# A change to a kernel

A Trainium2 kernel in raw Bass. Each change is traced through the code before it is run; then its result is given, and at the end why.

## The inputs

From the reference program:

~~~python
kernel_name = 'mk_seq_postln_d1_jaxref_r4_aea2b0'
~~~

The reference program's inputs, by name, type and shape:

~~~text
L0_attn_x: float32 [8, 512, 256]
L0_attn_w_down_q: float32 [128, 256]
L0_attn_w_down_kv: float32 [128, 256]
L0_attn_w_up_q: float32 [1024, 128]
L0_attn_w_up_k: float32 [1024, 128]
L0_attn_w_up_v: float32 [1024, 128]
L0_attn_w_out: float32 [256, 1024]
L0_attn_ln_scale: float32 [256]
L0_attn_ln_bias: float32 [256]
L0_ffn_w1_w: float32 [1024, 256]
L0_ffn_w1_s: float32 [1024]
L0_ffn_w2_w: float32 [1024, 256]
L0_ffn_w2_s: float32 [1024]
L0_ffn_h1_w: float32 [1024, 1024]
L0_ffn_h1_s: float32 [1024]
L0_ffn_h2_w: float32 [1024, 1024]
L0_ffn_h2_s: float32 [1024]
L0_ffn_w3_w: float32 [256, 1024]
L0_ffn_w3_s: float32 [256]
~~~

## The kernel

This version passes the check below. Parts that the changes do not touch are left out, as marked.

~~~python
from contextlib import ExitStack
import numpy as np
import concourse.bass as bass
from concourse import mybir
F32 = mybir.dt.float32
F32R = mybir.dt.float32r
I32 = mybir.dt.int32
ACT = mybir.ActivationFunctionType
ALU = mybir.AluOpType
AX = mybir.AxisListType
P = 128
NB, S, D = 8, 512, 256
H, DH = 16, 64
L = 128
F = 1024
TT = S // P
DT = D // P
FT = F // P
NG, GH = 4, 4
HP = H // 2
EPS = 1e-5
RSQRT_MAGIC = 1597463007.0
NEWTON = 3
LN_STEPS = 2 * TT + 2 + 4 * NEWTON + TT
PROLOGUE = ([("hT", 0), ("hT", 1), ("c", 0), ("c", 1)] + [("v", t, 0) for t in range(TT)]
            + [("qk", w, e, g) for g in range(2) for w in range(2) for e in range(2)])
PER_SEQ = {"hT": DT, "c": 2, "v": 2 * TT, "qk": 4 * NG, "rb": HP, "ot": DT, "ob": TT // 2}
def nth(b, key):
    what = key[0]
    at = {"v": lambda t, half: TT * half + t, "qk": lambda w, e, g: 4 * g + 2 * w + e}.get(what, lambda i: i)(*key[1:])
    return PER_SEQ[what] * b + (at + 1)
def qk(w, g):
    return [("qk", w, 0, g), ("qk", w, 1, g)]
SCHED = [
    ([], [("rb", 7)], [("oh", 0, 0), ("oh", 0, 1)]),
    ([("oh", 0, 2)], [("ot", 0)], [("oh", 1, 0), ("oh", 1, 1)]),
    ([("oh", 1, 2), ("ot", 1)], [("rb", 0)], []),
    ([], [("ob", 0)], [("ob", 1)]),
    (qk(0, 2), [("rb", 1)], []),
    (qk(1, 2), [("v", 0, 1)], [("v", 1, 1)]),
    ([("v", 2, 1)], [("rb", 2)], [("v", 3, 1)]),
    (qk(0, 3), [], []),
    (qk(1, 3), [("rb", 3)], [("hT", 0)]),
    ([("hT", 1)], [("c", 0)], [("c", 1)]),
    ([], [("rb", 4)], [("v", 0, 0)]),
    (qk(0, 0), [("v", 1, 0)], []),
    (qk(1, 0), [("rb", 5)], [("v", 2, 0)]),
    ([("v", 3, 0)], [], []),
    (qk(0, 1), [("rb", 6)], []),
    (qk(1, 1), [], []),
]
STEP = {
    "pe": "S0 T0 T1 m0 S1 V0 T2 m1 V1 T3 V2 m2 V3",
    "act": "C H0 H1 m0 E0 H2 m1 H3 E1 m2 R",
    "dve": "W X0 L0 l L1 I m0 l X1 L2 l m1 L3 l m2",
    "pool": "A R",
}
NPLACE = 3
OT = 4
LN_PIECE = 3
LN1_STEP, LN2_STEP = 5, 4
LN1_STEP, LN2_STEP = 1, 4
LN2_STORE, XR_LOAD = 7, 8
OF_PREV = [("rb", 7)] + [("oh", d, i) if i < 3 else ("ot", d) for d in range(2) for i in range(4)] + [("ob", 0), ("ob", 1)]
OF_NEXT = PROLOGUE
LAST_USE = [key for places in SCHED for place in places for key in place][-1]
SLOTS = 2 * GH
QK_READS = 4
WF_AT, WF_COLS = [], 0
for _cols in (DT * F, DT * F, FT * F, FT * F, FT * D):
    WF_AT.append((WF_COLS, _cols))
    WF_COLS += _cols
LO_MASK = 0xFFF
CHECKS = 8
CHUNK = WF_COLS // (NB * CHECKS)
NBK, NWH = 4, 4
BACK = TT // 2
def build(nc, x, w_dn, w_upq, w_upk, w_upv, w_o, ln_sb, rope, wf, s1, s2, sh1, sh2, s3, out):
    x1_dram = nc.dram_tensor("x1_dram", (NB, P, TT * D), F32, kind="Internal").ap()
    ident_sem = nc.alloc_semaphore("ident_built")
    with ExitStack() as keep:
        ident = keep.enter_context(nc.sbuf_tensor("ident", [P, P], F32))
        low_bits = keep.enter_context(nc.sbuf_tensor("low_bits", [P, CHUNK], I32))
        attention(nc, x, w_dn, w_upq, w_upk, w_upv, w_o, ln_sb, rope, x1_dram, ident, ident_sem, wf, low_bits)
        ffn(nc, x1_dram, wf, s1, s2, sh1, sh2, s3, out, ident, low_bits)
def layernorm(nc, dve, rows, dst, stats, mv, ve, y, t, chain, base):
    n = [0]
    wait_for = [0]
    def link(op, *args, last=False):
        if wait_for[0]:
            dve.wait_ge(chain, base + wait_for[0])
            wait_for[0] = 0
        op(*args).then_inc(chain, 1)
        n[0] += 1
        if last:
            wait_for[0] = n[0]
# ... lines 97 to 106 left out
    for _ in range(NEWTON):
# ... lines 108 to 114 left out
def all_of(steps):
    for _ in steps:
        pass
def attention(nc, x, w_dn, w_upq, w_upk, w_upv, w_o, ln_sb, rope, x1_dram, ident, ident_built, wf, low_bits):
    with ExitStack() as ctx:
        def sb(name, shape, dt=F32):
            return ctx.enter_context(nc.sbuf_tensor(name, shape, dt))
        def psum(name, shape):
            return ctx.enter_context(nc.psum_tensor(name, shape, F32))
        def sem(name):
            return ctx.enter_context(nc.semaphore(name))
        wdn = sb("wdn", [P, DT, 2 * L])
        wqk_hi = sb("wqk_hi", [P, 2, H * DH], F32R)
        wqk_lo = sb("wqk_lo", [P, 2, H * DH], F32R)
        wv_hi = sb("wv_hi", [P, H * DH], F32R)
        wv_lo = sb("wv_lo", [P, H * DH], F32R)
        wo = sb("wo", [P, HP, D])
        lnsb = sb("lnsb", [P, 2, DT])
        cs = sb("cs", [P, 2, S])
        xn = sb("xn", [P, TT, D])
        xr = sb("xr", [P, TT, D])
        c_hi = sb("c_hi", [P, 2, S], F32R)
        c_lo = sb("c_lo", [P, 2, S], F32R)
        rq = sb("rq", [P, 2, S])
        rm = sb("rm", [P, 3, S])
        hl = sb("hl", [P, 2, 2, S], F32R)
        q_st = sb("q_st", [P, SLOTS, S], F32R)
        k_st = sb("k_st", [P, SLOTS, 2, S], F32R)
        v_st = sb("v_st", [P, TT, H, 2 * DH], F32R)
        ex = sb("ex", [P, 2, TT, S])
        pt_hi = sb("pt_hi", [P, 2, S], F32R)
        pt_lo = sb("pt_lo", [P, 2, S], F32R)
        ua = sb("ua", [P, S])
        ub = sb("ub", [P, S])
        at = sb("at", [P, HP, S])
        negmax = sb("negmax", [P, 2, TT])
        rsum = sb("rsum", [P, H, TT])
        rinv = sb("rinv", [P, H, TT])
        rinv_b = sb("rinv_b", [P, TT, 2, DH])
        ln_t = [sb(f"ln_{n}", s) for n, s in (("st", [P, TT, 6]), ("mv", [P, TT, 2]), ("ve", [P, TT]),
                                              ("y", [P, TT]), ("t", [P, TT]))]
        hT = sb("hT", [P, DT, S])
        chunk = sb("chunk", [P, CHUNK], I32)
        raw = at
        ps_s = psum("ps_s", [P, TT, S])
        ps_t = psum("ps_t", [P, 2, S])
        ps_v = psum("ps_v", [P, S])
        ps_m = psum("ps_m", [P, S])
        w_loaded = sem("w_loaded")
        up_loaded = [sem(f"up{i}_loaded") for i in range(3)]
        w_hi_done = sem("w_hi_done")
        w_lo_done = sem("w_lo_done")
        xn_loaded = sem("xn_loaded")
        xr_loaded = sem("xr_loaded")
        ln1_chain = sem("ln1_chain")
        ln2_chain = sem("ln2_chain")
        x1_stored = sem("x1_stored")
        ready = {what: sem(f"{what}_ready") for what in PER_SEQ}
        done = {what: sem(f"{what}_done") for what in PER_SEQ}
        c_hi_done = sem("c_hi_done")
        v_hi_done = sem("v_hi_done")
        rope_mul = sem("rope_mul")
        rope_add = sem("rope_add")
        rope_hi = sem("rope_hi")
        rope_lo = sem("rope_lo")
        parked = sem("parked")
        placed = [[sem(f"placed_{n}{s}") for s in range(2)] for n in "qk"]
        s_ready = sem("s_ready")
        max_done = sem("max_done")
        exp_done = sem("exp_done")
        t_ready = sem("t_ready")
        pt_hi_done = sem("pt_hi_done")
        pt_lo_done = sem("pt_lo_done")
        pv_done = sem("pv_done")
        pv_copied = sem("pv_copied")
        u_summed = sem("u_summed")
        rinv_done = sem("rinv_done")
        rinv_b_done = sem("rinv_b_done")
        chunk_loaded = sem("chunk_loaded")
        chunk_seen = sem("chunk_seen")
        park = [[nc.dram_tensor(f"park_{n}{i}", (P, 4 * S), F32, kind="Internal").ap() for i in range(2)] for n in "qk"]
        x_v = x.rearrange("b (t p) d -> b p t d", p=P)
        wf_chunks = wf.rearrange("p (c n) -> c p n", n=CHUNK).bitcast(I32)
        x1_v = x1_dram.rearrange("b p (t d) -> b p t d", t=TT)
        def seqs(eng, body, prologue, epilogue):
            prologue()
            body(0, first=True)
            with eng.Fori(1, NB - 1) as b:
                body(b)
            body(NB - 1, last=True)
            epilogue()
        def keys(h, place, first, last):
            for key in SCHED[h][place]:
                of = -1 if key in OF_PREV else 1 if key in OF_NEXT else 0
                if not (first and of < 0) and not (last and of > 0):
                    yield key, of
        block = ctx.enter_context(nc.Block())
        @block.sync
        def _(sp):
            def moves(b, w, g):
                sp.wait_ge(rope_lo, 2 * NG * b + (2 * g + w + 1))
                spot = park[w][g % 2]
                sp.dma_start(spot, hl[:].rearrange("p e a s -> p (e a s)").bitcast(F32)).then_inc(parked, 16)
                sp.wait_ge(parked, 32 * NG * b + 16 * (2 * g + w + 1))
                s0 = GH * (g % 2)
                blocks = spot.rearrange("(j r) (e a s) -> a e r j s", j=GH, a=2, e=2)
                both = spot.rearrange("(j r) (e z) -> e r j z", j=GH, e=2)
                for half in range(2):
                    for e in range(2):
                        r0 = 64 * half + 32 * e
                        if w == 0:
                            sp.dma_start(q_st[r0:r0 + 32, s0:s0 + GH, :].bitcast(F32),
                                         blocks[half, e]).then_inc(placed[w][g % 2], 16)
                        else:
                            sp.dma_start(k_st[r0:r0 + 32, s0:s0 + GH].rearrange("r j a s -> r j (a s)").bitcast(F32),
                                         both[e]).then_inc(placed[w][g % 2], 16)
            def load_xn(b):
                sp.dma_start(xn[:], x_v[b]).then_inc(xn_loaded, 16)
            def load_xr(b):
                sp.dma_start(xr[:], x_v[b]).then_inc(xr_loaded, 16)
            def prologue():
                sp.dma_start(xn[:], x_v[0]).then_inc(xn_loaded, 16)
                sp.dma_start(lnsb[:], ln_sb).then_inc(w_loaded, 16)
                sp.dma_start(wdn[:], w_dn.rearrange("(k p) n -> p k n", p=P)).then_inc(w_loaded, 16)
                for i, w in enumerate((w_upq, w_upk, w_upv)):
                    sp.dma_start(raw[:, 2 * i:2 * i + 2, :], w.rearrange("p (a s) -> p a s", s=S)).then_inc(up_loaded[i], 16)
                sp.dma_start(cs[:], rope).then_inc(w_loaded, 16)
                sp.dma_start(wo[:], w_o.rearrange("(k p) n -> p k n", p=P)).then_inc(w_loaded, 16)
                load_xr(0)
                sp.wait_ge(done["hT"], DT)
                load_xn(1)
                for g in range(2):
                    for w in range(2):
                        moves(0, w, g)
            def store_x1(b):
                sp.wait_ge(ln2_chain, LN_STEPS * (b + 1))
                sp.dma_start(x1_v[b], xr[:]).then_inc(x1_stored, 16)
            def body(b, first=False, last=False):
                for h in range(H):
                    if h % (H // CHECKS) == 0:
                        i = h // (H // CHECKS)
                        sp.wait_ge(chunk_seen, CHECKS * b + (i + 1))
                        sp.dma_start(chunk[:], wf_chunks[CHECKS * b + i]).then_inc(chunk_loaded, 16)
                    if h == 0 and not last and not first:
                        sp.wait_ge(done["hT"], DT * b + DT)
                        load_xn(b + 1)
                    if h == LN2_STORE and not first:
                        store_x1(b - 1)
                    if h == XR_LOAD and not first:
                        sp.wait_ge(x1_stored, 16 * b)
                        load_xr(b)
                    for place in range(NPLACE):
                        for key, of in keys(h, place, first, last):
                            if key[0] == "qk" and key[2] == 1:
                                moves(b + of, key[1], key[3])
            def epilogue():
                store_x1(NB - 1)
                sp.wait_ge(x1_stored, 16 * NB)
            seqs(sp, body, prologue, epilogue)
        @block.tensor
        def _(pe):
            before = [None]
            def misc(b, key):
                what = key[0]
                if what in ("oh", "ot"):
                    d = key[1]
                    i = OT - 1 if what == "ot" else key[2]
                    if what == "oh" and i == 0:
                        pe.wait_ge(done[before[0][1][0]], nth(*before[0]))
                        pe.wait_ge(done["rb"], HP * b + HP)
                    for p in range(HP // OT * i, HP // OT * (i + 1)):
                        ins = nc.tensor.matmul(ps_m[:], wo[:, p, d * P:(d + 1) * P], at[:, p, :],
# ... lines 287 to 291 left out
                if before[0]:
                    pe.wait_ge(done[before[0][1][0]], nth(*before[0]))
                before[0] = (b, key)
                what = key[0]
# ... lines 296 to 299 left out
                elif what == "c":
                    pe.wait_ge(done["hT"], DT * b + DT)
                    for k in range(DT):
                        ins = nc.tensor.matmul(ps_m[:], wdn[:, k, key[1] * L:(key[1] + 1) * L], hT[:, k, :],
                                               start=k == 0, stop=k == DT - 1)
                elif what == "v":
                    pe.wait_ge(done["c"], 2 * b + 2)
                    t, half = key[1], key[2]
                    lhs = (c_hi, c_hi, c_lo)
# ... lines 309 to 312 left out
                elif what == "qk":
                    pe.wait_ge(done["c"], 2 * b + 2)
                    w, e, g = key[1:]
                    col = (2 * g + e) * P
# ... lines 317 to 327 left out
                elif what == "ob":
                    pe.wait_ge(done["ot"], DT * b + DT)
                    for i in range(2):
                        t = 2 * key[1] + i
# ... lines 332 to 335 left out
            def scores(b, h, pair):
                slot, g = h % SLOTS, h // GH
                if pair == 0 and h % GH == 0:
                    for w in range(2):
                        pe.wait_ge(placed[w][g % 2], 16 * QK_READS * (NG // 2 * b + (g // 2 + 1)))
                if h > 0:
                    pe.wait_ge(exp_done, TT * H * b + TT * (h - 1) + 2 * pair + 2)
# ... lines 343 to 350 left out
            def transposes(b, h, kt):
                n = TT * h + kt
                if kt == 0:
                    pe.wait_ge(exp_done, TT * H * b + TT * (h + 1))
                if n >= 2:
                    pe.wait_ge(pt_lo_done, TT * H * b + n - 1)
                for t in range(TT):
                    ins = nc.tensor.transpose(ps_t[:, kt % 2, t * P:(t + 1) * P], ex[:, h % 2, t, kt * P:(kt + 1) * P], ident[:])
                ins.then_inc(t_ready, 1)
            def values(b, h, kt):
                if kt == 0:
                    pe.wait_ge(pv_copied, H * b + h)
                    if h == 0:
                        pe.wait_ge(done["v"], 2 * TT * b + TT)
                    if h == H // 2:
                        pe.wait_ge(done["v"], 2 * TT * b + 2 * TT)
                pe.wait_ge(pt_lo_done, TT * H * b + TT * h + kt + 1)
                nc.tensor.matmul(ps_v[:], v_st[:, kt, h, :], pt_hi[:, kt % 2, :], start=kt == 0, stop=False)
                nc.tensor.matmul(ps_v[:], v_st[:, kt, h, :], pt_lo[:, kt % 2, :], start=False,
                                 stop=kt == TT - 1).then_inc(pv_done, 1)
            def prologue():
                pe.wait_ge(ident_built, 2)
                pe.wait_ge(w_loaded, 64)
                pe.wait_ge(w_lo_done, 3)
                for key in PROLOGUE:
                    misc(0, key)
                scores(0, 0, 0)
                scores(0, 0, 1)
            def body(b, first=False, last=False):
                if not first:
                    before[0] = (b, LAST_USE)
                def place(h, i):
                    for key, of in keys(h, i, first, last):
                        misc(b + of, key)
                def next_scores(h, pair):
                    if h + 1 < H:
                        scores(b, h + 1, pair)
                    elif not last:
                        scores(b + 1, 0, pair)
                for h in range(H):
                    for tok in STEP["pe"].split():
                        i = int(tok[1])
                        {"S": lambda: next_scores(h, i), "T": lambda: transposes(b, h, i), "m": lambda: place(h, i),
                         "V": lambda: values(b, h, i)}[tok[0]]()
            def epilogue():
                for key in OF_PREV:
                    misc(NB - 1, key)
            seqs(pe, body, prologue, epilogue)
        @block.scalar
        def _(act):
            def exps(b, h, pair):
                act.wait_ge(max_done, 2 * H * b + (2 * h + pair + 1))
                for t in (2 * pair, 2 * pair + 1):
                    nc.scalar.activation(ex[:, h % 2, t, :], ps_s[:, t, :], ACT.Exp, bias=negmax[:, h % 2, t:t + 1],
                                         accum_out=rsum[:, h, t:t + 1]).then_inc(exp_done, 1)
            def pt_his(b, h, kt):
                n = TT * h + kt
                act.wait_ge(t_ready, TT * H * b + (n + 1))
                if n >= 2:
                    act.wait_ge(pv_done, TT * H * b + (n - 1))
                nc.scalar.activation(pt_hi[:, kt % 2, :], ps_t[:, kt % 2, :], ACT.Copy).then_inc(pt_hi_done, 1)
            def copy_pv(b, h):
                act.wait_ge(pv_done, TT * H * b + (TT * h + TT))
                act.wait_ge(done["rb"], HP * b + h // 2)
                r = DH * (h % 2)
                nc.scalar.activation(ua[r:r + DH, :], ps_v[0:DH, :], ACT.Copy)
                nc.scalar.activation(ub[r:r + DH, :], ps_v[DH:2 * DH, :], ACT.Copy).then_inc(pv_copied, 1)
            def rope_his(b, w, g):
                act.wait_ge(rope_add, 2 * NG * b + (2 * g + w + 1))
                act.wait_ge(parked, 32 * NG * b + 16 * (2 * g + w))
                nc.scalar.activation(hl[:, :, 0, :], rm[:, 0:2, :], ACT.Copy).then_inc(rope_hi, 1)
            def misc(b, key):
                what = key[0]
                if what in ("c", "v", "ot", "qk"):
                    act.wait_ge(ready[what], nth(b, key))
                if what == "c":
                    nc.scalar.activation(c_hi[:, key[1], :], ps_m[:], ACT.Copy).then_inc(c_hi_done, 1)
                elif what == "v":
                    t, half = key[1:]
                    nc.scalar.activation(v_st[:, t, half * (H // 2):(half + 1) * (H // 2), 0:DH],
                                         ps_m[:].rearrange("p (h d) -> p h d", d=DH), ACT.Copy).then_inc(v_hi_done, 1)
                elif what == "qk":
                    w, e, g = key[1:]
                    if e == 0:
                        act.wait_ge(rope_add, 2 * NG * b + (2 * g + w))
                    nc.scalar.activation(rq[:, e, :], ps_m[:], ACT.Copy).then_inc(done["qk"], 1)
                elif what == "ot":
                    nc.scalar.activation(hT[:, key[1], :], ps_m[:], ACT.Copy).then_inc(done["ot"], 1)
            def prologue():
                for key in PROLOGUE:
                    misc(0, key)
                    if key[0] == "qk" and key[2] == 1:
                        rope_his(0, key[1], key[3])
                exps(0, 0, 0)
                exps(0, 0, 1)
            def body(b, first=False, last=False):
                def place(h, i):
                    for key, of in keys(h, i, first, last):
                        misc(b + of, key)
                def next_exps(h, pair):
                    if h + 1 < H:
                        exps(b, h + 1, pair)
                    elif not last:
                        exps(b + 1, 0, pair)
                def rope(h):
                    for i in range(NPLACE):
                        for key, of in keys(h, i, first, last):
                            if key[0] == "qk" and key[2] == 1:
                                rope_his(b + of, key[1], key[3])
                def copy_prev(h):
                    if h > 0:
                        copy_pv(b, h - 1)
                    elif not first:
                        copy_pv(b - 1, H - 1)
                for h in range(H):
                    for tok in STEP["act"].split():
                        i = int((tok + "0")[1])
                        {"C": lambda: copy_prev(h), "H": lambda: pt_his(b, h, i), "m": lambda: place(h, i),
                         "E": lambda: next_exps(h, i), "R": lambda: rope(h)}[tok[0]]()
            def epilogue():
                copy_pv(NB - 1, H - 1)
                for key in OF_PREV:
                    misc(NB - 1, key)
            seqs(act, body, prologue, epilogue)
        @block.vector
        def _(dve):
            def maxes(b, h, pair):
                dve.wait_ge(s_ready, 2 * H * b + (2 * h + pair + 1))
                nc.vector.tensor_reduce(negmax[:, h % 2, 2 * pair:2 * pair + 2], ps_s[:, 2 * pair:2 * pair + 2, :],
                                        AX.X, ALU.max, negate=True).then_inc(max_done, 1)
            def pt_los(b, h, kt):
                dve.wait_ge(pt_hi_done, TT * H * b + (TT * h + kt + 1))
                nc.vector.tensor_tensor(pt_lo[:, kt % 2, :], ps_t[:, kt % 2, :], pt_hi[:, kt % 2, :].bitcast(F32),
                                        ALU.subtract).then_inc(pt_lo_done, 1)
            def rinvs(b, p):
                dve.wait_ge(exp_done, TT * H * b + TT * 2 * (p + 1))
                r = rinv[:, 2 * p:2 * p + 2, :]
                nc.vector.reciprocal(r, rsum[:, 2 * p:2 * p + 2, :]).then_inc(rinv_done, 1)
                dve.wait_ge(rinv_done, HP * b + (p + 1))
                nc.vector.tensor_copy(rinv_b[:], r.rearrange("p h t -> p t h").unsqueeze(3).broadcast_to([P, TT, 2, DH])
                                      ).then_inc(rinv_b_done, 1)
            def misc(b, key):
# ... lines 493 to 495 left out
                if what == "hT":
                    d = key[1]
                    nc.vector.tensor_scalar(hT[:, d, :], ps_m[:], lnsb[:, 0, d:d + 1], lnsb[:, 1, d:d + 1],
                                            ALU.mult, ALU.add).then_inc(done["hT"], 1)
                elif what == "c":
                    dve.wait_ge(c_hi_done, 2 * b + (key[1] + 1))
                    nc.vector.tensor_tensor(c_lo[:, key[1], :], ps_m[:], c_hi[:, key[1], :].bitcast(F32),
                                            ALU.subtract).then_inc(done["c"], 1)
                elif what == "v":
                    t, half = key[1:]
                    dve.wait_ge(v_hi_done, nth(b, key))
                    heads = slice_of(half)
                    nc.vector.tensor_tensor(v_st[:, t, heads[0]:heads[1], DH:2 * DH],
                                            ps_m[:].rearrange("p (h d) -> p h d", d=DH),
                                            v_st[:, t, heads[0]:heads[1], 0:DH].bitcast(F32),
                                            ALU.subtract).then_inc(done["v"], 1)
                elif what == "rb":
                    p = key[1]
                    dve.wait_ge(u_summed, HP * b + (p + 1))
                    nc.vector.tensor_tensor(at[:, p, :], ps_m[:], ua[:], ALU.mult).then_inc(done["rb"], 1)
                elif what == "ob":
                    u = key[1]
                    dve.wait_ge(xr_loaded, 16 * b + 16)
                    v = xr[:, 2 * u:2 * u + 2, :].rearrange("p t d -> p (t d)")
                    nc.vector.scalar_tensor_tensor(out=v, in0=v, scalar=2.0, in1=ps_m[:], op0=ALU.mult,
                                                   op1=ALU.add).then_inc(done["ob"], 1)
            def ln1(b):
                dve.wait_ge(xn_loaded, 16 * b + 16)
                return layernorm(nc, dve, xn, xn, *ln_t, ln1_chain, LN_STEPS * b)
            def ln2(b):
                dve.wait_ge(done["ob"], 2 * b + 2)
                return layernorm(nc, dve, xr, xr, *ln_t, ln2_chain, LN_STEPS * b)
            def prologue():
                for i, (hi, lo, scale) in enumerate(((wqk_hi[:, 0], wqk_lo[:, 0], DH ** -0.5),
                                                     (wqk_hi[:, 1], wqk_lo[:, 1], 1.0), (wv_hi[:], wv_lo[:], 1.0))):
                    dve.wait_ge(up_loaded[i], 16)
                    r = raw[:, 2 * i:2 * i + 2, :].rearrange("p a s -> p (a s)")
                    nc.vector.tensor_scalar(hi, r, scale, None, ALU.mult).then_inc(w_hi_done, 1)
                    dve.wait_ge(w_hi_done, i + 1)
                    nc.vector.scalar_tensor_tensor(out=lo, in0=r, scalar=scale, in1=hi.bitcast(F32), op0=ALU.mult,
                                                   op1=ALU.subtract).then_inc(w_lo_done, 1)
                all_of(ln1(0))
                dve.wait_ge(w_loaded, 64)
                for key in PROLOGUE:
                    misc(0, key)
                maxes(0, 0, 0)
                maxes(0, 0, 1)
            def body(b, first=False, last=False):
                def place(h, i):
                    for key, of in keys(h, i, first, last):
                        misc(b + of, key)
                def next_maxes(h, pair):
                    if h + 1 < H:
                        maxes(b, h + 1, pair)
                    elif not last:
                        maxes(b + 1, 0, pair)
                def gather(h):
                    if h % (H // CHECKS) == (H // CHECKS) - 1:
                        n = h // (H // CHECKS)
                        dve.wait_ge(chunk_loaded, 16 * CHECKS * b + 16 * (n + 1))
                        dve.wait_ge(chunk_seen, CHECKS * b + (n + 1))
                        nc.vector.tensor_tensor(low_bits[:], low_bits[:], chunk[:], ALU.bitwise_or).then_inc(chunk_seen, 1)
                norms = [None]
                def piece(h):
                    if norms[0] is None:
                        return
                    for _ in range(LN_PIECE):
                        if next(norms[0], "end") == "end":
                            norms[0] = None
                            return
                for h in range(H):
                    if h == LN2_STEP and not first:
                        if norms[0]:
                            all_of(norms[0])
                        norms[0] = ln2(b - 1)
                    if h == LN1_STEP and not last:
                        if norms[0]:
                            all_of(norms[0])
                        norms[0] = ln1(b + 1)
                    for tok in STEP["dve"].split():
                        i = int((tok + "0")[1])
                        {"W": lambda: gather(h), "X": lambda: next_maxes(h, i), "L": lambda: pt_los(b, h, i),
                         "l": lambda: piece(h), "m": lambda: place(h, i),
                         "I": lambda: rinvs(b, h // 2) if h % 2 == 1 else None}[tok[0]]()
                if norms[0]:
                    all_of(norms[0])
            def epilogue():
                for key in OF_PREV:
                    misc(NB - 1, key)
                all_of(ln2(NB - 1))
            seqs(dve, body, prologue, epilogue)
        @block.gpsimd
        def _(pool):
            def add_parts(b, p):
                pool.wait_ge(pv_copied, H * b + (2 * p + 2))
                nc.gpsimd.tensor_tensor(ua[:], ua[:], ub[:], ALU.add).then_inc(u_summed, 1)
            def rotate(b, w, g):
                pool.wait_ge(done["qk"], nth(b, ("qk", w, 1, g)))
                if not isinstance(b, int) or b + w + g > 0:
                    pool.wait_ge(rope_lo, 2 * NG * b + (2 * g + w))
                cos, sin = cs[:, 0, :], cs[:, 1, :]
                nc.gpsimd.tensor_tensor(rm[:, 0, :], rq[:, 0, :], cos, ALU.mult)
                nc.gpsimd.tensor_tensor(rm[:, 1, :], rq[:, 0, :], sin, ALU.mult).then_inc(rope_mul, 1)
                nc.gpsimd.tensor_tensor(rm[:, 2, :], rq[:, 1, :], sin, ALU.mult)
                pool.wait_ge(rope_mul, 4 * NG * b + 2 * (2 * g + w) + 1)
                nc.gpsimd.tensor_tensor(rq[:, 0, :], rq[:, 1, :], cos, ALU.mult).then_inc(rope_mul, 1)
                pool.wait_ge(rope_mul, 4 * NG * b + 2 * (2 * g + w + 1))
                nc.gpsimd.tensor_tensor(rm[:, 0, :], rm[:, 0, :], rm[:, 2, :], ALU.subtract)
                nc.gpsimd.tensor_tensor(rm[:, 1, :], rm[:, 1, :], rq[:, 0, :], ALU.add).then_inc(rope_add, 1)
                pool.wait_ge(rope_hi, 2 * NG * b + (2 * g + w + 1))
                nc.gpsimd.tensor_tensor(hl[:, :, 1, :], rm[:, 0:2, :], hl[:, :, 0, :].bitcast(F32),
                                        ALU.subtract).then_inc(rope_lo, 1)
            def prologue():
                nc.gpsimd.memset(ident[:], 0.0).then_inc(ident_built, 1)
                pool.wait_ge(ident_built, 1)
                nc.gpsimd.affine_select(out=ident[:], in_=ident[:], compare_op=ALU.not_equal, fill=1.0, base=0,
                                        pattern=[[-1, P]], channel_multiplier=1).then_inc(ident_built, 1)
                nc.gpsimd.memset(low_bits[:], 0).then_inc(chunk_seen, 1)
                pool.wait_ge(w_loaded, 64)
                for g in range(2):
                    for w in range(2):
                        rotate(0, w, g)
            def body(b, first=False, last=False):
                for h in range(H):
                    if h % 2 == 0 and h > 0:
                        add_parts(b, h // 2 - 1)
                    elif h == 0 and not first:
                        add_parts(b - 1, HP - 1)
                    for i in range(NPLACE):
                        for key, of in keys(h, i, first, last):
                            if key[0] == "qk" and key[2] == 1:
                                rotate(b + of, key[1], key[3])
            def epilogue():
                add_parts(NB - 1, HP - 1)
            seqs(pool, body, prologue, epilogue)
def slice_of(half):
    return half * (H // 2), (half + 1) * (H // 2)
def ffn(nc, x1_dram, wf, s1, s2, sh1, sh2, s3, out, ident, low_bits):
    with ExitStack() as ctx:
        def sb(name, shape, dt=F32):
            return ctx.enter_context(nc.sbuf_tensor(name, shape, dt))
        def sem(name):
            return ctx.enter_context(nc.semaphore(name))
        with nc.sbuf_tensor("w_f32", [P, WF_COLS], F32) as w_f32:
            pass
        w_r = sb("w_r", [P, WF_COLS], F32R)
        sc = sb("sc", [P, 4, FT])
        s3_sb = sb("s3_sb", [P, DT])
# ... lines 644 to 654 left out
        bank = ctx.enter_context(nc.psum_tensor("bank", [P, NBK, S], F32))
        bank_y = ctx.enter_context(nc.psum_tensor("bank_y", [P, DT, S], F32))
        bank_x = ctx.enter_context(nc.psum_tensor("bank_x", [P, 2, S], F32))
# ... lines 658 to 682 left out
        def seqs(eng, seq):
            seq(0, 0, 1, first=True)
            with eng.Fori(0, NB // 2 - 1) as i:
                seq(2 * i + 1, 1, i + 2)
                seq(2 * i + 2, 0, i + 2)
            seq(NB - 1, 1, None, last=True)
        @block.sync
        def _(sp):
# ... lines 691 to 694 left out
            for i, (at, cols) in enumerate(WF_AT):
                sp.dma_start(w_f32[:, at:at + cols], wf[:, at:at + cols]).then_inc(w_loaded[i], 16)
            sp.dma_start(xf[1][:], x1_v[1]).then_inc(xf_loaded[1], 16)
            def store(b, u):
                sp.wait_ge(ln_chain, LN_STEPS * b + LN_STEPS)
                sp.dma_start(out_v[b], xf[u][:]).then_inc(stored, 16)
            def seq(b, u, load, first=False, last=False):
                if not first:
                    store(b - 1, 1 - u)
                    if not last:
                        sp.wait_ge(stored, 16 * b)
                        sp.dma_start(xf[1 - u][:], x1_v[b + 1]).then_inc(xf_loaded[1 - u], 16)
            seqs(sp, seq)
            store(NB - 1, 1)
            sp.wait_ge(stored, 16 * NB)
        @block.tensor
        def _(pe):
            def x_in(u, load):
                pe.wait_ge(xf_loaded[u], 16 * load)
                for d in range(DT):
                    for t in range(TT):
                        ins = nc.tensor.transpose(bank_x[:, d, t * P:(t + 1) * P], xf[u][:, t, d * P:(d + 1) * P],
                                                  ident[:])
                    ins.then_inc(x_turned, 1)
            def back(b):
                for v in range(BACK):
                    for t in (2 * v, 2 * v + 1):
                        for d in range(DT):
                            if t == 0:
                                pe.wait_ge(y_copied, DT * b + d + 1)
                            ins = nc.tensor.transpose(bank_x[:, v, (t % 2) * D + d * P:(t % 2) * D + (d + 1) * P],
                                                      yT[:, d, t * P:(t + 1) * P], ident[:])
                    ins.then_inc(y_turned, 1)
            def network(dt):
                def weights(i, m, k, width):
                    at = WF_AT[i][0] + k * width + m * P
                    return (w_r if dt == F32R else w_f32)[:, at:at + P]
                def product(dst, w, x, k, k_tiles):
                    for part in range(2):
                        xp = x[:, k, part, :] if dt == F32R else x[:, k, part, :].bitcast(F32)
                        ins = nc.tensor.matmul(dst, w, xp, start=k + part == 0, stop=k + part == k_tiles)
                    return ins
                def begin(b, n, first):
                    m = n - NBK
                    if m < 0:
                        if not first:
                            pe.wait_ge(gelu_done, 2 * FT * b + (m + 1))
                    elif m < 2 * FT:
                        pe.wait_ge((gate_done, gated)[m % 2], FT * b + (m // 2 + 1))
                    else:
                        pe.wait_ge(gelu_done, 2 * FT * b + (m - 2 * FT + 1))
                    return bank[:, n % NBK, :]
                def seq(b, u, load, first=False, last=False):
                    for m in range(FT):
                        for j in range(2):
# ... lines 750 to 752 left out
                            for k in range(DT):
                                if m == 0 and j == 0:
                                    pe.wait_ge(xT_lo, DT * b + (k + 1))
                                ins = product(dst, weights(j, m, k, F), xT, k, DT)
                            ins.then_inc(filled, 1)
# ... lines 758 to 795 left out
        @block.gpsimd
        def _(pool):
            pool.wait_ge(flag_steps, 4)
            flag = pool.value_load(general[0:1, 0:1], min_val=0, max_val=1)
            with pool.If(flag > 0):
                for i in range(len(WF_AT)):
                    pool.wait_ge(w_rounded[i], 1)
                pool.dma_start(w_f32[:], wf).then_inc(w_again, 16)
        @block.scalar
        def _(act):
            def x_parts(b):
                for d in range(DT):
                    act.wait_ge(x_turned, DT * b + (d + 1))
                    nc.scalar.activation(xT[:, d, 0, :], bank_x[:, d, :], ACT.Copy).then_inc(xT_hi, 1)
            def hi(b, n, dst):
                nc.scalar.activation(dst[:, n % FT, 0, :], whole[:, n % NWH, :], ACT.Copy).then_inc(hi_done, 1)
            def seq(b, u, load, first=False, last=False):
                for m in range(FT + 1):
                    if m < FT:
                        act.wait_ge(filled, 4 * FT * b + (2 * m + 1))
                        if m >= 2:
                            act.wait_ge(gated, FT * b + (m - 1))
                        nc.scalar.activation(gate[:, m % 2, :], bank[:, 2 * m % NBK, :], ACT.Silu,
                                             scale=sc[:, 0, m:m + 1]).then_inc(gate_done, 1)
                    if m > 0:
                        act.wait_ge(gated, FT * b + m)
                        hi(b, m - 1, act_a)
                for j, dst in enumerate((act_b, act_a)):
                    for m in range(FT):
                        n = FT + FT * j + m
                        act.wait_ge(filled, 4 * FT * b + (FT + n + 1))
                        act.wait_ge(lo_done, 3 * FT * b + (n - NWH + 1))
                        nc.scalar.activation(whole[:, n % NWH, :], bank[:, (FT + n) % NBK, :], ACT.Gelu,
                                             scale=sc[:, 2 + j, m:m + 1]).then_inc(gelu_done, 1)
                        act.wait_ge(gelu_done, 2 * FT * b + (n - FT + 1))
                        hi(b, n, dst)
                if not last:
                    x_parts(b + 1)
                for d in range(DT):
                    act.wait_ge(y_ready, DT * b + (d + 1))
                    nc.scalar.activation(yT[:, d, :], bank_y[:, d, :], ACT.Copy,
                                         scale=s3_sb[:, d:d + 1]).then_inc(y_copied, 1)
            act.wait_ge(sc_loaded, 80)
            x_parts(0)
            for i in (2, 4):
                act.wait_ge(w_loaded[i], 16)
                at, cols = WF_AT[i]
                nc.scalar.activation(w_r[:, at:at + cols], w_f32[:, at:at + cols], ACT.Copy).then_inc(w_rounded[i], 1)
            seqs(act, seq)
        @block.vector
        def _(dve):
            def x_parts(b):
                for d in range(DT):
                    dve.wait_ge(xT_hi, DT * b + (d + 1))
                    nc.vector.tensor_tensor(xT[:, d, 1, :], bank_x[:, d, :], xT[:, d, 0, :].bitcast(F32),
                                            ALU.subtract).then_inc(xT_lo, 1)
            def lo(b, n, dst):
                dve.wait_ge(hi_done, 3 * FT * b + (n + 1))
                nc.vector.tensor_tensor(dst[:, n % FT, 1, :], whole[:, n % NWH, :], dst[:, n % FT, 0, :].bitcast(F32),
                                        ALU.subtract).then_inc(lo_done, 1)
            def finish(b, u):
                for v in range(BACK):
                    dve.wait_ge(y_turned, BACK * b + (v + 1))
                    rows = xf[u][:, 2 * v:2 * v + 2, :].rearrange("p t d -> p (t d)")
                    nc.vector.tensor_tensor(rows, rows, bank_x[:, v, :], ALU.add).then_inc(y_added, 1)
                dve.wait_ge(y_added, BACK * b + BACK)
                all_of(layernorm(nc, dve, xf[u], xf[u], *ln_t, ln_chain, LN_STEPS * b))
            def seq(b, u, load, first=False, last=False):
                for m in range(FT + 1):
                    if m < FT:
                        dve.wait_ge(filled, 4 * FT * b + (2 * m + 2))
                        dve.wait_ge(gate_done, FT * b + (m + 1))
                        nc.vector.scalar_tensor_tensor(out=whole[:, m % NWH, :], in0=bank[:, (2 * m + 1) % NBK, :],
                                                       scalar=sc[:, 1, m:m + 1], in1=gate[:, m % 2, :], op0=ALU.mult,
                                                       op1=ALU.mult).then_inc(gated, 1)
                    if m > 0:
                        lo(b, m - 1, act_a)
# ... lines 873 to 876 left out
                if not last:
                    x_parts(b + 1)
            nc.vector.tensor_scalar(low_bits[:], low_bits[:], LO_MASK, None, ALU.bitwise_and).then_inc(flag_steps, 1)
            dve.wait_ge(flag_steps, 1)
            nc.vector.tensor_reduce(low[:], low_bits[:], AX.X, ALU.max).then_inc(flag_steps, 1)
            dve.wait_ge(flag_across, 1)
            nc.vector.tensor_reduce(low[0:1, :], bank_x[0:1, 0, 0:P], AX.X, ALU.max).then_inc(flag_steps, 1)
            dve.wait_ge(flag_steps, 3)
            nc.vector.tensor_scalar(general[:], low[0:1, :], 1.0, None, ALU.min).then_inc(flag_steps, 1)
            dve.wait_ge(sc_loaded, 80)
            x_parts(0)
            for i in (0, 1, 3):
                dve.wait_ge(w_loaded[i], 16)
                at, cols = WF_AT[i]
                nc.vector.tensor_copy(w_r[:, at:at + cols], w_f32[:, at:at + cols]).then_inc(w_rounded[i], 1)
            seqs(dve, seq)
            finish(NB - 1, 1)
def kernel(**inputs):
# ... lines 895 to 898 left out
    A, B = "L0_attn_", "L0_ffn_"
    def even_odd(w):
        return w.reshape(NG, GH, DH // 2, 2, L).transpose(4, 0, 3, 1, 2).reshape(L, H * DH)
# ... lines 902 to 904 left out
    rope = np.stack([np.tile(fn(twice).T, (GH, 1)) for fn in (np.cos, np.sin)], 1).astype(f32)
    def per_partition(v):
        return v.reshape(-1, P).T
    def k_tiles(w):
        return w.reshape(w.shape[0], -1, P).transpose(2, 1, 0).reshape(P, -1)
# ... lines 910 to 916 left out
        "wf": np.concatenate([k_tiles(got[B + n + "_w"]) for n in ("w1", "w2", "h1", "h2", "w3")], 1),
# ... lines 918 to 923 left out
    args = [nc.dram_tensor(k, v.shape, mybir.dt.from_np(v.dtype), kind="ExternalInput").ap() for k, v in arrays.items()]
    out = nc.dram_tensor("out", (NB, S, D), F32, kind="ExternalOutput").ap()
# ... lines 926 to 928 left out
~~~

## The check

Each version is built for the chip and then run in the instruction-level simulator with its race detector on. The run must end, and the outputs must be finite and agree with the reference within bounds. A version can fail by a data race, a semaphore race, a deadlock, NaN or inf, wrong values, a read of memory that it has not written, or a refusal by the build. The simulator fills memory that was never written with NaN and refuses most reads of bytes that still belong to an earlier tile.

## Change 1, to the kernel above

~~~diff
--- before.py
+++ after.py
@@ -23,7 +23,7 @@
 NEWTON = 3
 LN_STEPS = 2 * TT + 2 + 4 * NEWTON + TT
 PROLOGUE = ([("hT", 0), ("hT", 1), ("c", 0), ("c", 1)] + [("v", t, 0) for t in range(TT)]
-            + [("qk", w, e, g) for g in range(2) for w in range(2) for e in range(2)])
+            + [("qk", w, e, g) for g in range(2) for w in range(2) for e in range(2) if (w, g) != (1, 1)])
 PER_SEQ = {"hT": DT, "c": 2, "v": 2 * TT, "qk": 4 * NG, "rb": HP, "ot": DT, "ob": TT // 2}
 def nth(b, key):
     what = key[0]
@@ -32,27 +32,27 @@
 def qk(w, g):
     return [("qk", w, 0, g), ("qk", w, 1, g)]
 SCHED = [
-    ([], [("rb", 7)], [("oh", 0, 0), ("oh", 0, 1)]),
+    (qk(1, 1), [("rb", 7)], [("oh", 0, 0), ("oh", 0, 1)]),
     ([("oh", 0, 2)], [("ot", 0)], [("oh", 1, 0), ("oh", 1, 1)]),
-    ([("oh", 1, 2), ("ot", 1)], [("rb", 0)], []),
-    ([], [("ob", 0)], [("ob", 1)]),
-    (qk(0, 2), [("rb", 1)], []),
-    (qk(1, 2), [("v", 0, 1)], [("v", 1, 1)]),
-    ([("v", 2, 1)], [("rb", 2)], [("v", 3, 1)]),
-    (qk(0, 3), [], []),
-    (qk(1, 3), [("rb", 3)], [("hT", 0)]),
-    ([("hT", 1)], [("c", 0)], [("c", 1)]),
-    ([], [("rb", 4)], [("v", 0, 0)]),
-    (qk(0, 0), [("v", 1, 0)], []),
-    (qk(1, 0), [("rb", 5)], [("v", 2, 0)]),
-    ([("v", 3, 0)], [], []),
-    (qk(0, 1), [("rb", 6)], []),
-    (qk(1, 1), [], []),
+    ([("oh", 1, 2), ("ot", 1)], [("rb", 0)], qk(0, 2)),
+    ([("ob", 0)], [("ob", 1)], []),
+    (qk(1, 2), [("rb", 1)], []),
+    ([("v", 0, 1)], [("v", 1, 1)], [("v", 2, 1)]),
+    (qk(0, 3), [("rb", 2)], [("v", 3, 1)]),
+    ([], [("hT", 0)], [("hT", 1)]),
+    (qk(1, 3), [("rb", 3)], []),
+    ([], [("c", 0)], [("c", 1)]),
+    (qk(0, 0), [("rb", 4)], []),
+    ([("v", 0, 0)], [("v", 1, 0)], []),
+    (qk(1, 0), [("rb", 5)], []),
+    ([("v", 2, 0)], [("v", 3, 0)], []),
+    ([("rb", 6)], [], qk(0, 1)),
+    ([], [], []),
 ]
 STEP = {
     "pe": "S0 T0 T1 m0 S1 V0 T2 m1 V1 T3 V2 m2 V3",
-    "act": "C H0 H1 m0 E0 H2 m1 H3 E1 m2 R",
-    "dve": "W X0 L0 l L1 I m0 l X1 L2 l m1 L3 l m2",
+    "act": "C H0 H1 m0 E0 H2 m1 R H3 E1 m2",
+    "dve": "X0 L0 l L1 I m0 l X1 L2 l m1 L3 l m2 W",
     "pool": "A R",
 }
 NPLACE = 3
@@ -71,8 +71,10 @@
     WF_AT.append((WF_COLS, _cols))
     WF_COLS += _cols
 LO_MASK = 0xFFF
-CHECKS = 8
-CHUNK = WF_COLS // (NB * CHECKS)
+CHUNK = 256
+CHECKS = [(8, 10, 4 * CHUNK), (11, 13, 4 * CHUNK), (14, 15, 3 * CHUNK)]
+PER_SEQ_CHUNKS = sum(width for _, _, width in CHECKS) // CHUNK
+assert NB * sum(width for _, _, width in CHECKS) == WF_COLS
 NBK, NWH = 4, 4
 BACK = TT // 2
 def build(nc, x, w_dn, w_upq, w_upk, w_upv, w_o, ln_sb, rope, wf, s1, s2, sh1, sh2, s3, out):
@@ -136,7 +138,7 @@
         c_hi = sb("c_hi", [P, 2, S], F32R)
         c_lo = sb("c_lo", [P, 2, S], F32R)
         rq = sb("rq", [P, 2, S])
-        rm = sb("rm", [P, 3, S])
+        rm = sb("rm", [P, 4, S])
         hl = sb("hl", [P, 2, 2, S], F32R)
         q_st = sb("q_st", [P, SLOTS, S], F32R)
         k_st = sb("k_st", [P, SLOTS, 2, S], F32R)
@@ -154,7 +156,6 @@
         ln_t = [sb(f"ln_{n}", s) for n, s in (("st", [P, TT, 6]), ("mv", [P, TT, 2]), ("ve", [P, TT]),
                                               ("y", [P, TT]), ("t", [P, TT]))]
         hT = sb("hT", [P, DT, S])
-        chunk = sb("chunk", [P, CHUNK], I32)
         raw = at
         ps_s = psum("ps_s", [P, TT, S])
         ps_t = psum("ps_t", [P, 2, S])
@@ -194,7 +195,7 @@
         chunk_seen = sem("chunk_seen")
         park = [[nc.dram_tensor(f"park_{n}{i}", (P, 4 * S), F32, kind="Internal").ap() for i in range(2)] for n in "qk"]
         x_v = x.rearrange("b (t p) d -> b p t d", p=P)
-        wf_chunks = wf.rearrange("p (c n) -> c p n", n=CHUNK).bitcast(I32)
+        wf_v = wf.rearrange("p (b n) -> b p n", b=NB)
         x1_v = x1_dram.rearrange("b p (t d) -> b p t d", t=TT)
         def seqs(eng, body, prologue, epilogue):
             prologue()
@@ -243,20 +244,23 @@
                 load_xr(0)
                 sp.wait_ge(done["hT"], DT)
                 load_xn(1)
-                for g in range(2):
-                    for w in range(2):
-                        moves(0, w, g)
+                for w, g in ((0, 0), (1, 0), (0, 1)):
+                    moves(0, w, g)
             def store_x1(b):
                 sp.wait_ge(ln2_chain, LN_STEPS * (b + 1))
                 sp.dma_start(x1_v[b], xr[:]).then_inc(x1_stored, 16)
             def body(b, first=False, last=False):
                 for h in range(H):
-                    if h % (H // CHECKS) == 0:
-                        i = h // (H // CHECKS)
-                        sp.wait_ge(chunk_seen, CHECKS * b + (i + 1))
-                        sp.dma_start(chunk[:], wf_chunks[CHECKS * b + i]).then_inc(chunk_loaded, 16)
+                    for i, (at, _, width) in enumerate(CHECKS):
+                        if h == at:
+                            if i == 0 and not last:
+                                sp.wait_ge(done["hT"], DT * b + 2 * DT)
+                            else:
+                                sp.wait_ge(chunk_seen, PER_SEQ_CHUNKS * b + (4 * i + 1))
+                            sp.dma_start(xn[:].rearrange("p t d -> p (t d)")[:, 0:width],
+                                         wf_v[b][:, 4 * CHUNK * i:4 * CHUNK * i + width]).then_inc(chunk_loaded, 16)
                     if h == 0 and not last and not first:
-                        sp.wait_ge(done["hT"], DT * b + DT)
+                        sp.wait_ge(chunk_seen, PER_SEQ_CHUNKS * b + 1)
                         load_xn(b + 1)
                     if h == LN2_STORE and not first:
                         store_x1(b - 1)
@@ -432,7 +436,7 @@
                 elif what == "qk":
                     w, e, g = key[1:]
                     if e == 0:
-                        act.wait_ge(rope_add, 2 * NG * b + (2 * g + w))
+                        act.wait_ge(rope_mul, 4 * NG * b + 2 * (2 * g + w))
                     nc.scalar.activation(rq[:, e, :], ps_m[:], ACT.Copy).then_inc(done["qk"], 1)
                 elif what == "ot":
                     nc.scalar.activation(hT[:, key[1], :], ps_m[:], ACT.Copy).then_inc(done["ot"], 1)
@@ -453,8 +457,10 @@
                     elif not last:
                         exps(b + 1, 0, pair)
                 def rope(h):
+                    if h == 0:
+                        return
                     for i in range(NPLACE):
-                        for key, of in keys(h, i, first, last):
+                        for key, of in keys(h - 1, i, first, last):
                             if key[0] == "qk" and key[2] == 1:
                                 rope_his(b + of, key[1], key[3])
                 def copy_prev(h):
@@ -550,11 +556,13 @@
                     elif not last:
                         maxes(b + 1, 0, pair)
                 def gather(h):
-                    if h % (H // CHECKS) == (H // CHECKS) - 1:
-                        n = h // (H // CHECKS)
-                        dve.wait_ge(chunk_loaded, 16 * CHECKS * b + 16 * (n + 1))
-                        dve.wait_ge(chunk_seen, CHECKS * b + (n + 1))
-                        nc.vector.tensor_tensor(low_bits[:], low_bits[:], chunk[:], ALU.bitwise_or).then_inc(chunk_seen, 1)
+                    for i, (_, at, width) in enumerate(CHECKS):
+                        if h == at:
+                            dve.wait_ge(chunk_loaded, 16 * len(CHECKS) * b + 16 * (i + 1))
+                            for n in range(width // CHUNK):
+                                dve.wait_ge(chunk_seen, PER_SEQ_CHUNKS * b + (4 * i + n + 1))
+                                nc.vector.tensor_tensor(low_bits[:], low_bits[:], xn[:, n, :].bitcast(I32),
+                                                        ALU.bitwise_or).then_inc(chunk_seen, 1)
                 norms = [None]
                 def piece(h):
                     if norms[0] is None:
@@ -597,11 +605,11 @@
                 nc.gpsimd.tensor_tensor(rm[:, 0, :], rq[:, 0, :], cos, ALU.mult)
                 nc.gpsimd.tensor_tensor(rm[:, 1, :], rq[:, 0, :], sin, ALU.mult).then_inc(rope_mul, 1)
                 nc.gpsimd.tensor_tensor(rm[:, 2, :], rq[:, 1, :], sin, ALU.mult)
-                pool.wait_ge(rope_mul, 4 * NG * b + 2 * (2 * g + w) + 1)
-                nc.gpsimd.tensor_tensor(rq[:, 0, :], rq[:, 1, :], cos, ALU.mult).then_inc(rope_mul, 1)
+                nc.gpsimd.tensor_tensor(rm[:, 3, :], rq[:, 1, :], cos, ALU.mult).then_inc(rope_mul, 1)
                 pool.wait_ge(rope_mul, 4 * NG * b + 2 * (2 * g + w + 1))
                 nc.gpsimd.tensor_tensor(rm[:, 0, :], rm[:, 0, :], rm[:, 2, :], ALU.subtract)
-                nc.gpsimd.tensor_tensor(rm[:, 1, :], rm[:, 1, :], rq[:, 0, :], ALU.add).then_inc(rope_add, 1)
+                nc.gpsimd.tensor_tensor(rm[:, 1, :], rm[:, 1, :], rm[:, 3, :], ALU.add).then_inc(rope_add, 1)
+            def rope_los(b, w, g):
                 pool.wait_ge(rope_hi, 2 * NG * b + (2 * g + w + 1))
                 nc.gpsimd.tensor_tensor(hl[:, :, 1, :], rm[:, 0:2, :], hl[:, :, 0, :].bitcast(F32),
                                         ALU.subtract).then_inc(rope_lo, 1)
@@ -612,9 +620,9 @@
                                         pattern=[[-1, P]], channel_multiplier=1).then_inc(ident_built, 1)
                 nc.gpsimd.memset(low_bits[:], 0).then_inc(chunk_seen, 1)
                 pool.wait_ge(w_loaded, 64)
-                for g in range(2):
-                    for w in range(2):
-                        rotate(0, w, g)
+                for w, g in ((0, 0), (1, 0), (0, 1)):
+                    rotate(0, w, g)
+                    rope_los(0, w, g)
             def body(b, first=False, last=False):
                 for h in range(H):
                     if h % 2 == 0 and h > 0:
@@ -625,6 +633,10 @@
                         for key, of in keys(h, i, first, last):
                             if key[0] == "qk" and key[2] == 1:
                                 rotate(b + of, key[1], key[3])
+                    for i in range(NPLACE if h else 0):
+                        for key, of in keys(h - 1, i, first, last):
+                            if key[0] == "qk" and key[2] == 1:
+                                rope_los(b + of, key[1], key[3])
             def epilogue():
                 add_parts(NB - 1, HP - 1)
             seqs(pool, body, prologue, epilogue)
~~~

### Trace

1. Diff in order.
- PROLOGUE drops `("qk",1,e,1)`; SCHED moves qk, v, hT, ob and `("rb",6)` to other heads or places, all through the one bank `ps_m`.
- STEP: act `R` moves before `H3`; dve `W` goes last.
- CHUNK = 256, CHECKS becomes a list, PER_SEQ_CHUNKS is new; `low_bits` shrinks to 256 columns.
- `rm` grows to 4 rows; `chunk` goes; `wf_v` replaces `wf_chunks`.
- sp: three prologue moves; weight pieces load into `xn`; waits on `done["hT"]` and `chunk_seen` change.
- act: the `rq` wait becomes `rope_mul`; `rope` serves head h-1.
- dve: `gather` reads `xn`.
- pool: `rotate` uses `rm[:, 3]`; `rope_los` is split off and runs one head later.

2. Space. Attention bytes per partition: ident 512, low_bits 1024, wdn 2048, wqk 16384, wv 8192, wo 8192, lnsb 16, cs/xn/xr 12288, c 8192, rq 4096, rm 8192, hl 8192, q_st 16384, k_st 32768, v_st 32768, ex 16384, pt 8192, ua/ub 4096, at 16384, negmax/rsum/rinv 544, rinv_b 2048, ln 176, hT 4096. The sum is 211168. The Trainium skill's SBUF page gives about 208 KiB usable, 212992. About 1.8 KB remain; the net growth is +2048 -1408 -384 = 256. It fits.

3. Counts of qk. `qk(1,1)` is in neither OF_PREV nor OF_NEXT, so `of` = 0, and it runs at h=0 of its own sequence. The order is (0,0),(1,0),(0,1) from the prologue or the previous body, then (1,1),(0,2),(1,2),(0,3),(1,3), then the next three. `nth` numbers them 4g+2w+e, the same order. LAST_USE is now `("qk",0,1,1)`, the last key of PROLOGUE too. For b=1, `before` gives 16+6 = 22 as the wait: 16 from sequence 0 and 6 from the next. In the last body those three pairs are skipped, and `before` ends at `("rb",6)`, ahead of the epilogue's rb 7. This agrees.

4. Does the `ps_m` accumulation of oh stay unbroken? oh d=0: h0 m2, h1 m0, ot h1 m1. oh d=1: h1 m2, h2 m0, ot at h2 m0. Nothing lies between. `qk(0,2)` at h2 m2 follows rb 0. ob moves to h3 m0, m1 and waits `done["ot"]`. Unbroken.

5. Can pool wait on itself? At head h it issues `rotate` for h, then `rope_los` for h-1; rotate k waits `rope_lo` of k-1. Adjacent qk heads would hang. The heads are 0,2,4,6,8,10,12,14: never adjacent, and 14 is finished at h=15. So rotate at 4 finds the `rope_lo` from head 3. `rope(0)` returning early loses nothing because h=15 holds no keys. No cycle here.

6. Does act's `R` complete? At h=7 it waits `rope_add` of head 6's rotate, which depends on act's own m0 at h=6, and `parked` for (1,2), which sp parks at its h=4 after pool's h=5. At h=1 it waits `parked` of (0,1), parked by sp at h=14 after a `chunk_seen` wait met by dve's `W` at h=13. At h=11 it needs (1,3), parked after sp's h=8 waits: hT (h=7) and x1 storage (ln2 starts at h=4; 26 steps at 9 per head end in h=6). All precede.

7. Rotation data. Act writes `rq` for the next pair after `rope_mul >= 4*NG*b + 2*(2g+w)`, both increments of the previous rotate. The second sits on `rm[:, 3] = rq[:, 1]*cos`, the last reader of `rq`; earlier readers precede it on Pool. The GPSIMD page warns that cores may drift between instructions, yet an instruction completes only when all eight cores are done, and each core takes its share in order; these operands are elementwise on the same partitions, so the increment covers the earlier reads. Nothing later reads `rq`, since the add now takes `rm[:, 3]`. `rm` is overwritten only after `rope_lo` of k-1, itself after act's `rope_hi` read. `rm[:, 3]` is written before it is read, with a `rope_mul` wait between.

8. Can a move overwrite `q_st` still being read? `qk(0,3)` at h=6 m0 comes before `S1`, which scores head 7 pair 1 from slot 7; its move writes slots 4..7. The PE order alone does not close it. The move waits `rope_lo`, after `rope_hi`, issued by act at h=7 `R`. Act passed h=6 `E1` before that, whose `max_done` wait follows dve's max, which follows `s_ready` of head 7 pair 1. So the scores have finished. `qk(0,0)` at h=10 m0 against head 11 closes through h=10 `E1`. `qk(0,2)` and `qk(0,1)` are at m2, after `S1`. The K pairs come later still.

9. Are placements in time? scores of head 4 at h=3 need (1,1), finished at h=1 and moved at sp's h=0 program point. Head 8 at h=7 needs (1,2), ready at h=5; head 12 at h=11 needs (1,3), ready at h=9; next head 0 at h=15 needs (1,0), ready at h=13. The park buffers are reused after pe's `placed` waits on the previous group: (0,2) after h=15's wait, (0,3) after h=3's. In time.

10. `xn` shared with weights. Per sequence 4+4+3 = 11 pieces of 256; 8*2816 = 22528 = WF_COLS. Body 0: x for 1 loads in the prologue, ln1 runs h=1..3, hT transposes at h=7, and at h=8 sp waits `done["hT"]` >= 4, which only sequence 1's hT reaches. Then 1024 columns land; dve reads at the end of h=10 with `chunk_loaded` 16, `chunk_seen` 1..4 becoming 2..5. sp at h=11 waits 5, at h=14 waits 9. dve at h=15 uses 9..11, ending at 12. Body 1 h=0 waits 12 before `load_xn(2)`. The removed hT wait there is implied by the h=8 wait. Body 7 h=8 waits 78 = 11*7+1, all earlier pieces. The third piece writes 768 columns and n goes 0..2, so only written bytes are read.

11. sp and dve around these: dve `W` at h=13 needs sp's h=11 load, held only by head-10 moves (pool h=11) and dve h=10. dve `W` at h=15 needs sp's h=14 load, issued before the h=14 move and after head-12's (pool h=13). ln1 at h=1 needs h=0's load, issued before the h=0 move. No cycle.

12. Remaining schedule. c for b+1 at h=9 follows `qk(1,3)` at h=8 and v half 1 at h=5,6. v half 0 at h=11,13 follows values of heads 0..7. hT at h=7 follows ob at h=3. rb 6 at h14 m0 needs `add_parts` 6, which needs act's `C` at h=14, first on act; it also needs `rinvs` 6 from h=13. `bitwise_or` on I32 views is the same operation as before. The printed lines of layernorm and hT loading are partly left out; their buffers and counts are unchanged.

13. Weighing: no fault stands. The riskiest new access is the weight load into `xn` at h=8, closed by `sp.wait_ge(done["hT"], DT * b + 2 * DT)`; next is the early `qk(0,3)`, closed through `E1` before `R`. The forecast is a pass, with residual doubt over the unprinted lines.

Verdict before the run: it passes the check (chance of passing: 88 in 100).

### Result

The version passed the check.

## Why change 1 passed

A near version deadlocked:

~~~text
DeadlockException: Deadlock detected!
simulate(): machine quiescent with 46 timeline(s) still parked — deadlock:
  core 0 I-3634: parked on SemWait { wait: SyncWait { sync_type: semaphore, id: 138, ant_name: Some("max_done"), wait_mode: sem_ge_imm, wait_value: Some(5), wait_reg: None }, receive_overhead_ns: 8 }
  core 0 I-5289: parked on SemWait { wait: SyncWait { sync_type: semaphore, id: 148, ant_name: Some("chunk_loaded"), wait_mode: sem_ge_imm, wait_value: Some(32), wait_reg: None }, receive_overhead_ns: 11 }
[cut]
~~~

From that version to this one (the hunks that bear on the fault; 3 others are left out):

~~~diff
--- before.py
+++ after.py
@@ -53,5 +53,5 @@
     "pe": "S0 T0 T1 m0 S1 V0 T2 m1 V1 T3 V2 m2 V3",
     "act": "C H0 H1 m0 E0 H2 m1 R H3 E1 m2",
-    "dve": "W X0 L0 l L1 I m0 l X1 L2 l m1 L3 l m2",
+    "dve": "X0 L0 l L1 I m0 l X1 L2 l m1 L3 l m2 W",
     "pool": "A R",
 }
@@ -72,6 +72,8 @@
     WF_COLS += _cols
 LO_MASK = 0xFFF
-CHECKS = 16
-CHUNK = WF_COLS // (NB * CHECKS)
+CHUNK = 256
+CHECKS = [(8, 10, 4 * CHUNK), (11, 13, 4 * CHUNK), (14, 15, 3 * CHUNK)]
+PER_SEQ_CHUNKS = sum(width for _, _, width in CHECKS) // CHUNK
+assert NB * sum(width for _, _, width in CHECKS) == WF_COLS
 NBK, NWH = 4, 4
 BACK = TT // 2
@@ -251,10 +252,14 @@
             def body(b, first=False, last=False):
                 for h in range(H):
-                    if h % (H // CHECKS) == 0:
-                        i = h // (H // CHECKS)
-                        sp.wait_ge(chunk_seen, CHECKS * b + (i + 1))
-                        sp.dma_start(chunk[:], wf_chunks[CHECKS * b + i]).then_inc(chunk_loaded, 16)
+                    for i, (at, _, width) in enumerate(CHECKS):
+                        if h == at:
+                            if i == 0 and not last:
+                                sp.wait_ge(done["hT"], DT * b + 2 * DT)
+                            else:
+                                sp.wait_ge(chunk_seen, PER_SEQ_CHUNKS * b + (4 * i + 1))
+                            sp.dma_start(xn[:].rearrange("p t d -> p (t d)")[:, 0:width],
+                                         wf_v[b][:, 4 * CHUNK * i:4 * CHUNK * i + width]).then_inc(chunk_loaded, 16)
                     if h == 0 and not last and not first:
-                        sp.wait_ge(done["hT"], DT * b + DT)
+                        sp.wait_ge(chunk_seen, PER_SEQ_CHUNKS * b + 1)
                         load_xn(b + 1)
                     if h == LN2_STORE and not first:
@@ -552,9 +557,11 @@
                         maxes(b + 1, 0, pair)
                 def gather(h):
-                    if h % (H // CHECKS) == (H // CHECKS) - 1:
-                        n = h // (H // CHECKS)
-                        dve.wait_ge(chunk_loaded, 16 * CHECKS * b + 16 * (n + 1))
-                        dve.wait_ge(chunk_seen, CHECKS * b + (n + 1))
-                        nc.vector.tensor_tensor(low_bits[:], low_bits[:], chunk[:], ALU.bitwise_or).then_inc(chunk_seen, 1)
+                    for i, (_, at, width) in enumerate(CHECKS):
+                        if h == at:
+                            dve.wait_ge(chunk_loaded, 16 * len(CHECKS) * b + 16 * (i + 1))
+                            for n in range(width // CHUNK):
+                                dve.wait_ge(chunk_seen, PER_SEQ_CHUNKS * b + (4 * i + n + 1))
+                                nc.vector.tensor_tensor(low_bits[:], low_bits[:], xn[:, n, :].bitcast(I32),
+                                                        ALU.bitwise_or).then_inc(chunk_seen, 1)
                 norms = [None]
                 def piece(h):
~~~

The place most exposed was the weight check, a ring across sp, act, pool and dve. In the near version every head h loaded one chunk on sp ahead of that head's moves, and dve ran `W` first.

`max_done` 5 is `exps(0, 2, 0)`, act's `E0` at h=1; `chunk_loaded` 32 is `gather` at h=1. The message names semaphores, not engines; in the printed code only `exps` on act waits on `max_done` and only `gather` on dve waits on `chunk_loaded`. dve needs sp's second load. sp is still in `moves(0, 1, 1)` of h=0, waiting for `rope_lo`. That needs act's `R` at h=1, which stands behind `E0`. `E0` needs dve's `X0`, which stands behind `W`.

Rule, from the code: a gather may wait only for a load whose preceding moves need nothing that dve issues after that gather.

`CHECKS = [(8, 10, ...), (11, 13, ...), (14, 15, ...)]` keeps it. The h=8 load follows the h=6 move (`R` at h=7), the h=11 load follows the h=10 move (`R` at h=11), and the h=14 load precedes its own head's move and follows the h=12 move (`R` at h=13). Their gathers come at h=10, 13 and 15. `W` placed last would break the printed ring too; each alone was not run. In the starting kernel, an even-head load before its moves, gathered at the next odd head, protected the same lines.

On a chip. No chip run of this version is shown, and a pass in the simulator leaves that open.

The trace in hindsight. The forecast was right. Step 11 decided it: the h=11 and h=14 weight loads are placed against the moves ahead of them and the gathers that consume them. It does not place the h=8 load and its gather at h=10, which step 10 treats only by counts and the `done["hT"]` wait. It stops at pool and does not follow `R` back through `E0` and `max_done` to `X0`, the link the near run exposed; step 6 lists `R`'s other waits.

Step 6 is false in "26 steps at 9 per head": the dve string holds four `l` tokens and `LN_PIECE` is 3, so 12 per head. 26 steps still end in h=6, if each yield is one step; that rests on left-out `layernorm` lines.

The space sum, 211168 bytes, and the `chunk_seen` values 5, 9, 12 and 78 recount correctly. The pass settles the doubt over space and unprinted lines for this checker only.

To carry over. When one queue carries both a prefetch and moves that wait on other engines, trace each consumer's wait back through the moves issued before that load, and check that none needs an instruction placed behind the consumer on its own engine.
